# A change to a kernel

A Trainium2 kernel in raw Bass. Each change is traced through the code before it is run; then its result is given, and at the end why.

## The inputs

From the reference program:

~~~python
kernel_name = 'mk_cond_resid_d2_seqx_r2_b19722'
_drawn_inputs = setup_inputs
def setup_inputs(seed: int=0):
    np.random.seed(seed)
    _w = jnp.asarray
    def _rec_inputs():
        import jax
        import jax.numpy as jnp
        _rk = jax.random.key(seed)
        x = -0.000125 + 0.9999 * jax.random.normal(jax.random.fold_in(_rk, 1), (8, 512, 2048), jnp.float32)
        _lenS = 512 - jax.random.randint(jax.random.fold_in(_rk, 7), (8,), 0, max(1, 512 // 4) + 1, jnp.int32)
        _lenS2 = 512 - jax.random.randint(jax.random.fold_in(_rk, 8), (8,), 0, max(1, 512 // 4) + 1, jnp.int32)
        itok_B_3_7 = jax.random.randint(jax.random.fold_in(_rk, 11), (8,), 3, 8, jnp.int32)
        itok_B_0_23 = jax.random.randint(jax.random.fold_in(_rk, 12), (8,), 0, 24, jnp.int32)
        return (x, itok_B_3_7, itok_B_0_23)
    x, itok_B_3_7, itok_B_0_23 = _rec_inputs()
    def _L0_cond_setup():
        import jax, jax.numpy as jnp
        import numpy as np
        MAX_LORAS, OUT, IN = (8, 2048, 2048)
        B, S = (4, 1024)
        key = jax.random.key(seed)
        k1, k2, k3 = jax.random.split(key, 3)
        x = jax.random.normal(k1, (B, S, IN), dtype=jnp.float32)
        weight = jax.random.normal(k2, (MAX_LORAS, OUT, IN), dtype=jnp.float32) * 0.02
        adapter_ids = jax.random.randint(k3, (B,), 0, MAX_LORAS, dtype=jnp.int32)
        return {'x': x, 'weight': weight, 'adapter_ids': adapter_ids}
    _L0_cond_all = _L0_cond_setup()
    _L0_cond_in = {k: v for k, v in _L0_cond_all.items() if k in ('weight',)}
    del _L0_cond_all
    def _L1_cond_setup():
        import jax, jax.numpy as jnp
        import numpy as np
        R = 16
        ALPHA = 32
        SCALING = ALPHA / R
        SLOTS = 32
        IN_F = 2048
        OUT_F = 2048
        B, T = (8, 512)
        key = jax.random.key(seed)
        k1, k2, k3, k4, k5, k6 = jax.random.split(key, 6)
        x = jax.random.normal(k1, (B, T, IN_F), dtype=jnp.float32)
        adapter_mapping = jax.random.randint(k2, (B,), 0, SLOTS, dtype=jnp.int32)
        W = jax.random.normal(k3, (OUT_F, IN_F), dtype=jnp.float32) * 0.02
        b = jax.random.normal(k4, (OUT_F,), dtype=jnp.float32) * 0.02
        lora_As = jax.random.normal(k5, (SLOTS, IN_F, R), dtype=jnp.float32) * 0.02
        lora_Bs = jax.random.normal(k6, (SLOTS, R, OUT_F), dtype=jnp.float32) * 0.02
        return {'x': x, 'adapter_mapping': adapter_mapping, 'W': W, 'b': b, 'lora_As': lora_As, 'lora_Bs': lora_Bs}
    _L1_cond_all = _L1_cond_setup()
    _L1_cond_in = {k: v for k, v in _L1_cond_all.items() if k in ('W', 'b', 'lora_As', 'lora_Bs')}
    del _L1_cond_all
    return {'x': x, 'itok_B_3_7': itok_B_3_7, 'itok_B_0_23': itok_B_0_23, 'L0_cond_weight': _L0_cond_in['weight'], 'L1_cond_W': _L1_cond_in['W'], 'L1_cond_b': _L1_cond_in['b'], 'L1_cond_lora_As': _L1_cond_in['lora_As'], 'L1_cond_lora_Bs': _L1_cond_in['lora_Bs']}
def setup_inputs(seed=0):
    import zlib
    import numpy as np
    out = dict(_drawn_inputs(seed))
    spreads = {}
    factors = {'L1_cond_b': 5.385}
    for name, (base, spread) in spreads.items():
        noise = np.random.default_rng([zlib.crc32(name.encode()), seed]).standard_normal(out[name].shape)
        drawn = base * np.exp(spread * noise) if base else spread * noise
        out[name] = jnp.asarray(drawn.astype(out[name].dtype))
    for name, factor in factors.items():
        out[name] = (out[name] * factor).astype(out[name].dtype)
    return out
~~~

## The kernel

This version passes the check below. Parts that the changes do not touch are left out, as marked.

~~~python
from contextlib import ExitStack
import concourse.bass as bass
from concourse import mybir
P = 128
F32 = mybir.dt.float32
F32R = mybir.dt.float32r
I32 = mybir.dt.int32
ALU = mybir.AluOpType
ACT = mybir.ActivationFunctionType
LORA_SCALING = 32.0 / 16.0
A_SUM = [(2, 0, ALU.subtract), (0, 3, ALU.add), (2, 3, ALU.add), (0, None, None), (0, 1, ALU.add), (3, None, None),
         (1, 3, ALU.subtract)]
S6, S7, S1, S3, S4 = range(5)
B_SUM = [S6, S1, None, S3, None, S4, S7]
B_PLAIN = [None, None, 0, None, 3, None, None]
INTO = [((3, 1),), ((0, 1), (3, 1)), ((2, 1), (3, -1)), ((1, 1), (3, 1)), ((0, -1), (1, 1)), ((0, -1), (2, -1)),
        ((0, 1),)]
FIRST = [1, 3, 2, 0]
LAST = [6, 4, 5, 3]
BEGINS = [(S1, S4, S6), (S3,), (S7,), ()]
ADDS = [(), (S6,), (), (S1, S7)]
SUBTRACTS = [(), (), (S4,), (S3,)]
INNER = 7
IN_X = [True, False, True, False, True, True, False]
BEGIN = [True, True, False, False, False, False, True]
INNER_INTO = [0, 3, 1, 1, 3, 2, 0]
INNER_FIRST = [0, 2, 5, 1]
INNER_LAST = [6, 3, 5, 4]
PLACE = [0, 0, 0, 3, 1, 0, 2]
BANK_BEFORE = [2, 2, 2, 2, 2, 1, 3]
HAS_SUM = [False, True, True, False, True, True, False]
LOW_RANK = {(0, 4): 0, (0, 5): 4, (1, 4): 8, (1, 5): 12, (2, 0): 16, (2, 4): 20, (2, 5): 24, (3, 0): 28,
            (3, 4): 32, (3, 5): 36, (4, 0): 40, (4, 4): 44, (4, 5): 48, (5, 0): 52, (5, 5): 56, (6, 0): 60}
LOW_RANK_OF = [(3, 0), (1, 0), (1, 1), (3, 1), (0, 0), (2, 0), (2, 1), (0, 1)]
def build(nc, xT, ids0, ids1, w0T, w1T, bias, lora_a, lora_b, yT):
    NB, XC, _, KX, TOK = xT.shape
    ADAPTERS, NT, _, KT, _ = w0T.shape
    SLOTS, _, _, R = lora_a.shape
    HALF = KT // 2
    PARTS = 2
    NG = P // (2 * R)
    TILES = NB * NT
    Q = NT // 4
    OUTER = len(A_SUM)
    PER_GROUP = OUTER * INNER
    SEQ = (NB // 4) * PER_GROUP
    UNITS = OUTER * Q
    WL = 5
    BM = 7
    SPLITS = 2
    LOW = 4 * Q * 4
    XS = XC + 1
    WARM = 14
    def scratch(name, shape):
        return nc.dram_tensor(name, shape, F32, kind="Internal").ap()
    x1s = scratch("x1s", (NB, NT, P, TOK))
    xss = scratch("xss", (NB // 4, 5, 2, HALF, P, TOK))
    w1s = scratch("w1s", (PER_GROUP, Q, P, Q, P))
    hs = scratch("hs", (NB, P, TOK))
    bs = scratch("bs", (NB, 2, P, HALF * P))
    def x1_writes(n):
        quad = n % NT // HALF * 2 + n // NT % 4 // 2
        return 1 + len(BEGINS[quad] + ADDS[quad] + SUBTRACTS[quad])
    def x1_stores(n):
        return sum(x1_writes(i) for i in range(n % 2, n + 1, 2))
    def x_rows(b, c):
        place = (b * XC + c + XC - 1) % XS
        return slice(place * KX, (place + 1) * KX)
    def xc_sums(until):
        return sum(HAS_SUM[s % INNER] for s in range(until))
    def low_rank_tile(s):
        outer, j = divmod(s, INNER)
        first = LOW_RANK.get((outer % OUTER, j))
        return None if first is None else outer // OUTER * LOW + first
    def low_rank_place(i):
        group, e = divmod(i, LOW)
        quad, right = LOW_RANK_OF[e // HALF]
        row, m = divmod(e % HALF, Q)
        return group * 4 + quad % 2 * 2 + right, quad // 2 * HALF + e % HALF, quad, row * 2 + right, m
    with ExitStack() as ctx:
        def sem(name):
            return ctx.enter_context(nc.semaphore(name))
        bias_sb = ctx.enter_context(nc.sbuf_tensor("bias_sb", [P, NT], F32))
        ids_sb = ctx.enter_context(nc.sbuf_tensor("ids_sb", [1, 2, NB], I32))
        banks = [ctx.enter_context(nc.psum_tensor(f"bank{i}", [P, TOK], F32)) for i in range(8)]
        with ExitStack() as first:
            def sb1(name, shape, dt=F32):
                return first.enter_context(nc.sbuf_tensor(name, shape, dt))
            q_raw = [sb1(f"q_raw{i}", [P, 2, HALF, P]) for i in range(3)]
            sb1("q_rest", [P, 1920 - KX * TOK])
            x_raw = sb1("x_raw", [P, XS * KX, TOK])
# ... lines 92 to 108 left out
        with ExitStack() as second:
            def sb2(name, shape, dt=F32):
                return second.enter_context(nc.sbuf_tensor(name, shape, dt))
# ... lines 112 to 127 left out
        bank_y, bank_x = banks[0:4], banks[4:8]
# ... lines 129 to 149 left out
        a_hi_done = sem("a_hi_done")
        a_ready = sem("a_ready")
        b_loaded = sem("b_loaded")
        b_hi_done = sem("b_hi_done")
        b_ready = sem("b_ready")
# ... lines 155 to 159 left out
        b_stored = sem("b_stored")
# ... lines 161 to 168 left out
        bm_loaded = [sem(f"bm_loaded{i}") for i in range(BM)]
        low_rank_done = sem("low_rank_done")
# ... lines 171 to 179 left out
        acc_free = sem("acc_free")
        W_FIRST = [(0, 0), (1, 0), (0, 1), (1, 1), (0, 2), (0, 3), (1, 2), (1, 3)]
        def w_parts(n):
            return 2 * PARTS if n < 2 else PARTS
        def w_ks(n, part):
            size = KT // w_parts(n)
            return slice(part * size, (part + 1) * size)
        def w_count(n, part):
            if n < 2:
                return W_FIRST.index((n, part)) + 1
            return len(W_FIRST) + (n - 2) * PARTS + part + 1
        def w_done(n):
            return w_count(n, w_parts(n) - 1)
        def unit_quads(u):
            return [quad for quad in A_SUM[u // Q][:2] if quad is not None]
        def q_sum_count(u, step):
            return sum(len(unit_quads(i)) - 1 + 4 for i in range(u)) + (step > 0) * (len(unit_quads(u)) - 1) + (
                0, 0, 2, 3, 4)[step]
        def q_load_count(u, buf):
            return sum((v + i) % 3 == buf for v in range(u + 1) for i in range(len(unit_quads(v))))
        def piece(u, which):
            return q_raw[u % 3][:, which // 2, which % 2 * Q:(which % 2 + 1) * Q]
        def place_of(group, quad, i):
            return group * 4 + quad % 2 * 2 + i % 2, quad // 2 * HALF + i // 2 * Q
        C_LOADS = {4: (3, 3), 7: (3, 1), 11: (3, 2), 14: (0, 0), 16: (0, 3), 19: (0, 1), 22: (0, 2),
                   25: (1, 0), 28: (1, 2), 31: (1, 1), 34: (1, 3), 37: (2, 0), 40: (2, 2), 43: (2, 1), 46: (2, 3)}
        q_store = [[(0, 0), (6, 1), (5, 3)], [(1, 3), (4, 2)], [(2, 0)], [(3, 1)]]
        Q_STORES = [3, 5, 6, 7]
        block = ctx.enter_context(nc.Block())
        @block.sync
        def _(sp):
            def load_x_first(c):
                sp.dma_start(x_raw[:, x_rows(0, c)], xT[0, c]).then_inc(x_first[c], 16)
            sp.dma_start(ids_sb[:, 0, :], ids0).then_inc(ids0_loaded, 16)
            for c in range(2):
                load_x_first(c)
            sp.wait_ge(ids0_loaded, 16)
            for b in range(NB):
                adapter = sp.value_load(ids_sb[0:1, 0, b:b + 1], min_val=0, max_val=ADAPTERS - 1)
                for t in range(NT):
                    n = b * NT + t
                    s = n % 2
                    for i, (first_n, part) in enumerate(W_FIRST if n == 0 else ()):
                        ks = w_ks(first_n, part)
                        sp.dma_start(w_raw[first_n][:, ks], w0T[bass.ds(adapter, 1), first_n, :, ks]
                                     .rearrange("a p k o -> (a p) k o")).then_inc(w_first[first_n][part], 16)
                        for c in ((), (2,), (3,), (), (4, 5), (6, 7), (), ())[i]:
                            load_x_first(c)
                    if n >= 2:
                        sp.wait_ge(w_ready, w_done(n - 2))
                        for part in range(PARTS):
                            ks = w_ks(n, part)
                            sp.dma_start(w_raw[s][:, ks], w0T[bass.ds(adapter, 1), t, :, ks]
                                         .rearrange("a p k o -> (a p) k o")).then_inc(w_loaded[s][part], 16)
                    if n == 1:
                        sp.dma_start(ids_sb[:, 1, :], ids1).then_inc(ids1_loaded, 16)
                        sp.dma_start(bias_sb[:], bias).then_inc(bias_loaded, 16)
            def load_bm(i):
                b, o = low_rank_place(i)[0:2]
                sp.dma_start(bm[i % BM][:].bitcast(F32), bs[b, o // HALF, :, o % HALF * P:(o % HALF + 1) * P]
                             ).then_inc(bm_loaded[i % BM], 16)
            def load_hm(i):
                place = i // NT % 2
                sp.dma_start(hm[place][:].bitcast(F32), hs[low_rank_place(i)[0]]).then_inc(hm_loaded[place], 16)
            sp.wait_ge(q_stored, UNITS * INNER * 16)
            sp.wait_ge(x1_sum, TILES - NT + KX)
            for s in range(SEQ):
                for m in range(Q):
                    n = s * Q + m
                    if n >= WL:
                        sp.wait_ge(acc_done, n - WL + 1)
                    sp.dma_start(wl[n % WL][:, 1].bitcast(F32), w1s[s % PER_GROUP, m]).then_inc(wl_loaded[n % WL], 16)
                    if n == 2 * WL:
                        sp.wait_ge(b_stored, NB * 2 * 16)
                        for i in range(BM):
                            load_bm(i)
                        load_hm(0)
                        load_hm(NT)
                    old = low_rank_tile((n - WL) // Q) if n >= WL else None
                    if old is not None:
                        i = old + (n - WL) % Q
                        sp.wait_ge(low_rank_done, i + 1)
                        if i + BM < 2 * LOW:
                            load_bm(i + BM)
                        if (i + 1) % NT == 0 and i + 1 + NT < 2 * LOW:
                            sp.wait_ge(h_stored, NB * 16)
                            load_hm(i + 1 + NT)
            b, t = place_of(SEQ // PER_GROUP - 1, 0, INNER_INTO[INNER - 1])
            for m in range(1, Q, 2):
                sp.wait_ge(acc_free, (SEQ - 1) * Q + m + 1)
                sp.dma_start(yT[b, t + m], c0[:, INNER_INTO[INNER - 1], m]).then_inc(y0_last, 16)
            sp.wait_ge(y0_last, Q // 2 * 16)
        @block.gpsimd
        def _(pool):
            def load_x(b, c):
                pool.dma_start(x_raw[:, x_rows(b, c)], xT[b, c]).then_inc(x_loaded[c], 16)
            def load_a(b):
                slot = pool.value_load(ids_sb[0:1, 1, b:b + 1], min_val=0, max_val=SLOTS - 1)
                pool.dma_start(a_raw[:], lora_a[bass.ds(slot, 1)]
                               .rearrange("s p k r -> (s p) k r")).then_inc(a_loaded, 16)
            def load_b(b, half):
                if 2 * b + half > 0:
                    pool.wait_ge(b_ready, 2 * b + half)
                slot = pool.value_load(ids_sb[0:1, 1, b:b + 1], min_val=0, max_val=SLOTS - 1)
                for copy in range(P // R):
                    pool.dma_start(b_raw[copy * R:(copy + 1) * R, :],
                                   lora_b[bass.ds(slot, 1), :, half * HALF * P:(half + 1) * HALF * P]
                                   .rearrange("s r n -> (s r) n")).then_inc(b_loaded, 16)
            def store_b(b, half):
                pool.wait_ge(b_ready, 2 * b + half + 1)
                pool.dma_start(bs[b, half], b_mix[:].bitcast(F32)).then_inc(b_stored, 16)
            def store_h(b):
                pool.wait_ge(h_ready, (b + 1) * (NG // 2))
                pool.dma_start(hs[b], h_mix[:].bitcast(F32)).then_inc(h_stored, 16)
            def load_q(u):
                for i, quad in enumerate(unit_quads(u)):
                    buf = (u + i) % 3
                    for row in range(2):
                        tile = quad // 2 * HALF + row * Q + u % Q
                        ks = slice(quad % 2 * HALF, quad % 2 * HALF + HALF)
                        pool.dma_start(q_raw[buf][:, row], w1T[tile, :, ks]).then_inc(q_loaded[buf], 16)
            def store_q(u, step):
                if step == 0:
                    pool.wait_ge(q_loaded[u % 3], q_load_count(u, u % 3) * 2 * 16)
                pool.wait_ge(q_added, q_sum_count(u, step + 1))
                for j, which in q_store[step]:
                    pool.dma_start(w1s[u // Q * INNER + j, u % Q], piece(u, which)).then_inc(q_stored, 16)
            def load_xq(outer, q):
                group, o = divmod(outer, OUTER)
                row, right = q // 2 * Q, q % 2
                if B_SUM[o] is None:
                    source = x1s[group * 4 + B_PLAIN[o] % 2 * 2 + right,
                                 B_PLAIN[o] // 2 * HALF + row:B_PLAIN[o] // 2 * HALF + row + Q]
                else:
                    source = xss[group, B_SUM[o], right, row:row + Q]
                pool.dma_start(xq[q][:], source.rearrange("t p n -> p t n")).then_inc(xq_loaded[q], 16)
            def load_c(group, quad, i):
                b, t = place_of(group, quad, i)
                pool.dma_start(c_sum[quad][:, i], x1s[b, t:t + Q].rearrange("t p n -> p t n")
                               ).then_inc(c_loaded[quad][i], 16)
            def wl_lo(n):
                pool.wait_ge(wl_hi_done, n + 1)
                w = wl[n % WL]
                pool.tensor_tensor(w[:, 1], w[:, 1].bitcast(F32), w[:, 0].bitcast(F32), ALU.subtract
                                   ).then_inc(wl_ready, 1)
# ... lines 325 to 330 left out
            for b in range(NB):
                for t in range(NT):
                    n = b * NT + t
                    s = n % 2
                    quad = t // HALF * 2 + b % 4 // 2
                    pool.wait_ge(x1_sum, n + 1)
                    if n == TILES - 1:
                        load_c(0, 3, 0)
                    pool.dma_start(x1s[b, t], x1_raw[s][:]).then_inc(x1_stored[s], 16)
                    for i in BEGINS[quad]:
                        pool.dma_start(xss[b // 4, i, b % 2, t % HALF], x1_raw[s][:]).then_inc(x1_stored[s], 16)
                    for i in ADDS[quad]:
                        pool.dma_start(xss[b // 4, i, b % 2, t % HALF], x1_raw[s][:],
                                       accum_op=ALU.add).then_inc(x1_stored[s], 16)
                    for i in SUBTRACTS[quad]:
                        negatives += 1
                        pool.wait_ge(x1_neg_done, negatives)
                        pool.dma_start(xss[b // 4, i, b % 2, t % HALF], x1_neg[s][:],
                                       accum_op=ALU.add).then_inc(x1_stored[s], 16)
                    if t % KX == KX - 1:
                        next_b, next_c = divmod(b * XC + t // KX + XS, XC)
                        if next_b < NB:
                            load_x(next_b, next_c)
                    if t in (0, 6):
                        load_b(b, t // 6)
                    if t in (4, 10):
                        store_b(b, t // 10)
                    if t == 3 and b < NB - 1:
                        pool.wait_ge(a_ready, (b + 1) * NG)
                        load_a(b + 1)
                    if t == 1 and b > 0:
                        store_h(b - 1)
                    if n < UNITS * 4:
                        u, step = divmod(n, 4)
                        store_q(u, step)
                        if step == 1 and u + 1 < UNITS:
                            pool.wait_ge(q_stored, u * INNER * 16)
                            load_q(u + 1)
# ... lines 369 to 380 left out
            for n in range(3, SEQ * Q + 13):
# ... lines 382 to 384 left out
                outer, j = divmod(s, INNER)
                if step == 3 and s >= 0:
                    if outer < SEQ // INNER - 1 and j in (3, 4, 5):
                        pool.wait_ge(xc_ready, (s + 2) * SPLITS)
                        for q in ((1, 3), (0,), (2,))[j - 3]:
                            load_xq(outer + 1, q)
                if n == 10:
                    store_h(NB - 1)
                if n == 17:
                    pool.wait_ge(h_stored, NB * 16)
                    pool.wait_ge(b_stored, NB * 2 * 16)
                    for i in range(2):
                        pool.wait_ge(x1_stored[i], x1_stores(TILES - 2 + i) * 16)
                if n in C_LOADS:
                    load_c(0, *C_LOADS[n])
                if step == 1 and s >= 1:
                    for done, load in ((s - 1, False), (s - 3, True)):
                        if not 0 <= done < SEQ:
                            continue
                        done_outer, done_j = divmod(done, INNER)
                        group, o = divmod(done_outer, OUTER)
                        i = INNER_INTO[done_j]
                        for quad, _ in INTO[o]:
                            if LAST[quad] == o and INNER_LAST[i] == done_j:
                                b, t = place_of(group, quad, i)
                                if load and group == 0:
                                    pool.wait_ge(y_stored[quad][i], 16)
                                    load_c(1, quad, i)
                                if not load and done < SEQ - 1:
                                    pool.wait_ge(acc_free, (done + 1) * Q)
                                    pool.dma_start(yT[b, t:t + Q].rearrange("t p n -> p t n"), c_sum[quad][:, i]
                                                   ).then_inc(y_stored[quad][i], 16)
            for quad in range(4):
                for i in range(4):
                    last = LAST[quad] == OUTER - 1 and INNER_LAST[i] == INNER - 1
                    pool.wait_ge(y_stored[quad][i], (1 if last else 2) * 16)
        @block.scalar
        def _(act):
            def w_hi_part(n, part):
                s = n % 2
                if n < 2:
                    act.wait_ge(w_first[n][part], 16)
                else:
                    act.wait_ge(w_loaded[s][part], n // 2 * 16)
                ks = w_ks(n, part)
                act.activation(w_hi[s][:, ks], w_raw[s][:, ks], ACT.Copy).then_inc(w_hi_done, 1)
            def x_hi_part(b, c):
                if b == 0:
                    act.wait_ge(x_first[c], 16)
                else:
                    act.wait_ge(x_loaded[c], b * 16)
                act.activation(x_hi[:, c * KX:(c + 1) * KX, :], x_raw[:, x_rows(b, c), :],
                               ACT.Copy).then_inc(x_hi_done, 1)
            def a_hi(b):
                act.wait_ge(a_loaded, (b + 1) * 16)
                for g in range(NG):
                    act.activation(a_mix[:, :, g, 0:R], a_raw[:], ACT.Copy).then_inc(a_hi_done, 1)
            def h_hi(b):
                act.wait_ge(h_done, b + 1)
                if b > 0:
                    act.wait_ge(h_stored, b * 16)
                act.activation(h_mix[:], h_sum[:], ACT.Copy).then_inc(h_hi_done, 1)
            def b_hi(b, half):
                act.wait_ge(b_loaded, (2 * b + half + 1) * 16 * (P // R))
                if b + half > 0:
                    act.wait_ge(b_stored, (2 * b + half) * 16)
                act.activation(b_mix[:], b_raw[:], ACT.Copy, scale=LORA_SCALING).then_inc(b_hi_done, 1)
            def x1_hi_part(n):
                s = n % 2
                act.wait_ge(x1_sum, n + 1)
                if n >= 2:
                    old_b, old_t = divmod(n - 2, NT)
                    if old_t < NT - 1:
                        act.wait_ge(h_part, old_b * (NT - 1) + old_t + 1)
                    else:
                        act.wait_ge(h_done, old_b + 1)
                act.activation(x1_hi[s][:], x1_raw[s][:], ACT.Copy).then_inc(x1_hi_done, 1)
                if n % NT >= HALF:
                    act.wait_ge(x1_stored[s], x1_stores(n - 2) * 16)
                    act.activation(x1_neg[s][:], x1_raw[s][:], ACT.Copy, scale=-1.0).then_inc(x1_neg_done, 1)
            def wl_hi(n):
                act.wait_ge(wl_loaded[n % WL], (n // WL + 1) * 16)
                if n >= WL:
                    act.wait_ge(acc_done, n - WL + 1)
                act.activation(wl[n % WL][:, 0], wl[n % WL][:, 1].bitcast(F32), ACT.Copy).then_inc(wl_hi_done, 1)
            def xc_hi(s, h):
                ks = slice(h * (Q // SPLITS), (h + 1) * (Q // SPLITS))
                place = PLACE[s % INNER]
                if s >= 2:
                    act.wait_ge(acc_done, (s - 1) * Q)
                if HAS_SUM[s % INNER]:
                    act.wait_ge(term_done, xc_sums(s) * SPLITS + h + 1)
                else:
                    act.wait_ge(xq_loaded[place], (s // INNER + 1) * 16)
                act.activation(xc[s % 2][:, 0, ks], xq[place][:, ks], ACT.Copy).then_inc(xc_hi_done, 1)
            for c in range(XC):
                x_hi_part(0, c)
# ... lines 482 to 488 left out
            for b in range(NB):
                for t in range(NT):
# ... lines 491 to 508 left out
                    if n == TILES - 4:
                        act.wait_ge(x1_sum, TILES - HALF + KX)
                        for h in range(SPLITS):
                            xc_hi(0, h)
# ... lines 513 to 517 left out
            for n in range(3, SEQ * Q):
                s, m = divmod(n, Q)
                wl_hi(n)
                if m >= 2 and s + 1 < SEQ:
                    xc_hi(s + 1, m - 2)
                if n == 4:
                    h_hi(NB - 1)
            b, t = place_of(SEQ // PER_GROUP - 1, 0, INNER_INTO[INNER - 1])
            for m in range(0, Q, 2):
# ... lines 527 to 530 left out
        def _(dve):
            def w_lo_part(n, part):
                s = n % 2
                ks = w_ks(n, part)
                dve.wait_ge(w_hi_done, w_count(n, part))
                dve.tensor_tensor(w_lo[s][:, ks], w_raw[s][:, ks], w_hi[s][:, ks].bitcast(F32),
                                  ALU.subtract).then_inc(w_ready, 1)
            def x_lo_part(b, c):
                ks = slice(c * KX, (c + 1) * KX)
                dve.wait_ge(x_hi_done, b * XC + c + 1)
                dve.tensor_tensor(x_lo[:, ks, :], x_raw[:, x_rows(b, c), :], x_hi[:, ks, :].bitcast(F32),
                                  ALU.subtract).then_inc(x_ready, 1)
            def a_lo(b):
                for g in range(NG):
                    dve.wait_ge(a_hi_done, b * NG + g + 1)
                    dve.tensor_tensor(a_mix[:, :, g, R:2 * R], a_raw[:], a_mix[:, :, g, 0:R].bitcast(F32),
                                      ALU.subtract).then_inc(a_ready, 1)
            def h_lo(b):
                dve.wait_ge(h_hi_done, b + 1)
                for g in range(1, NG, 2):
                    rows = slice(g * 2 * R, (g + 1) * 2 * R)
                    dve.tensor_tensor(h_mix[rows, :], h_sum[rows, :], h_mix[rows, :].bitcast(F32),
                                      ALU.subtract).then_inc(h_ready, 1)
            def b_lo(b, half):
                dve.wait_ge(b_hi_done, 2 * b + half + 1)
                dve.scalar_tensor_tensor(out=b_mix[P // 2:P, :], in0=b_raw[P // 2:P, :], scalar=LORA_SCALING,
                                         in1=b_mix[P // 2:P, :].bitcast(F32), op0=ALU.mult,
                                         op1=ALU.subtract).then_inc(b_ready, 1)
            def add_low_rank(i, bank):
                b, o, quad, inner, m = low_rank_place(i)
                dve.wait_ge(low_rank_done, i + 1)
                dve.wait_ge(c_loaded[quad][inner], (i // LOW + 1) * 16)
                tile = c_sum[quad][:, inner, m]
                dve.scalar_tensor_tensor(out=tile, in0=bank[:], scalar=bias_sb[:, o:o + 1], in1=tile, op0=ALU.add,
                                         op1=ALU.add).then_inc(low_rank_added, 1)
            def sum_q(u, step):
                a = [piece(u, which) for which in range(4)]
# ... lines 568 to 574 left out
                if step == 1:
# ... lines 576 to 578 left out
                    dve.wait_ge(q_added, q_sum_count(u, 1) + 1)
                    dve.tensor_tensor(a[2], a[0], a[2], ALU.subtract).then_inc(q_added, 1)
                if step == 2:
                    dve.wait_ge(q_added, q_sum_count(u, 2))
                    dve.tensor_tensor(a[0], a[3], a[0], ALU.subtract).then_inc(q_added, 1)
                if step == 3:
                    dve.wait_ge(q_added, q_sum_count(u, 3))
                    dve.tensor_tensor(a[1], a[1], a[0], ALU.subtract).then_inc(q_added, 1)
            def add_terms(s, h):
                if s >= SEQ or not HAS_SUM[s % INNER]:
                    return
                j, loads = s % INNER, (s // INNER + 1) * 16
                ks = slice(h * (Q // SPLITS), (h + 1) * (Q // SPLITS))
                into = xq[PLACE[j]][:, ks]
                if j == 1:
                    dve.wait_ge(xq_loaded[1], loads)
                    dve.wait_ge(xc_ready, (s - 1) * SPLITS + h + 1)
                    dve.tensor_tensor(into, xq[1][:, ks], into, ALU.subtract).then_inc(term_done, 1)
                if j in (2, 4):
                    dve.wait_ge(xq_loaded[3], loads)
                    dve.wait_ge(xc_ready, (s - 1) * SPLITS + h + 1)
                    dve.tensor_tensor(into, xq[3][:, ks], into, ALU.subtract).then_inc(term_done, 1)
                if j == 5:
                    dve.wait_ge(xq_loaded[2], loads)
                    dve.tensor_tensor(into, xq[2][:, ks], into, ALU.subtract).then_inc(term_done, 1)
            def xc_lo(s, h):
                if s >= SEQ:
                    return
                ks = slice(h * (Q // SPLITS), (h + 1) * (Q // SPLITS))
                dve.wait_ge(xc_hi_done, s * SPLITS + h + 1)
                dve.tensor_tensor(xc[s % 2][:, 1, ks], xq[PLACE[s % INNER]][:, ks], xc[s % 2][:, 0, ks].bitcast(F32),
                                  ALU.subtract).then_inc(xc_ready, 1)
            dve.memset(x_lo[:, KT - 2:].bitcast(F32), 0.0).then_inc(zeros_ready, 1)
            for c in range(XC):
# ... lines 613 to 622 left out
            for b in range(NB):
                for t in range(NT):
# ... lines 625 to 638 left out
                    dve.tensor_tensor(x1_lo[s][:], x1_raw[s][:], x1_hi[s][:].bitcast(F32),
                                      ALU.subtract).then_inc(x1_ready, 1)
                    if t == NT - 1 and b < NB - 1:
                        x_lo_part(b + 1, XC - 1)
# ... lines 643 to 655 left out
            for h in range(SPLITS):
                xc_lo(1, h)
            h_lo(NB - 1)
            for h in range(SPLITS):
                add_terms(2, h)
            dve.wait_ge(bias_loaded, 16)
            for s in range(SEQ):
                outer, j = divmod(s, INNER)
                group, o = divmod(outer, OUTER)
                i = INNER_INTO[j]
                bank = bank_x if IN_X[j] else bank_y
                first_low = low_rank_tile(s)
                for m in range(Q):
                    dve.wait_ge(acc_done, s * Q + m + 1)
                    if s > 0:
                        dve.wait_ge(acc_free, (s - 1) * Q + m + 1)
                    for quad, sign in INTO[o]:
                        tile = c_sum[quad][:, i, m]
                        if m == 0 and FIRST[quad] == o and INNER_FIRST[i] == j:
                            dve.wait_ge(c_loaded[quad][i], (group + 1) * 16)
                        if sign > 0:
                            op = dve.tensor_tensor(tile, bank[m][:], tile, ALU.add)
                        else:
                            op = dve.tensor_tensor(tile, tile, bank[m][:], ALU.subtract)
                    op.then_inc(acc_free, 1)
                    if first_low is not None:
                        dve.wait_ge(acc_free, s * Q + m + 1)
                        add_low_rank(first_low + m, bank_y[m])
                    if s > 0 and m in (0, 1):
                        xc_lo(s + 1, m)
                    if m == Q - 1 and s > 0:
                        for h in range(SPLITS):
                            add_terms(s + 2, h)
        @block.tensor
        def _(pe):
            def add_h(n):
                b, t, s = n // NT, n % NT, n % 2
                pe.wait_ge(x1_ready, n + 1)
                if t == 0:
                    pe.wait_ge(a_ready, (b + 1) * NG)
                    if b > 0:
                        pe.wait_ge(h_ready, b * (NG // 2))
                a_k = a_mix[:, t, :, :].rearrange("p q r -> p (q r)")
                pe.matmul(h_sum[:], a_k, x1_hi[s][:], start=(t == 0), stop=False)
                mm = pe.matmul(h_sum[:], a_k, x1_lo[s][:], start=False, stop=(t == NT - 1))
                mm.then_inc(h_done if t == NT - 1 else h_part, 1)
            def add_first(n, k):
                b, t, s = n // NT, n % NT, n % 2
                size = KT // w_parts(n)
                if k % size == 0:
                    pe.wait_ge(w_ready, w_count(n, k // size))
                if t == 0 and k % KX == 0:
                    pe.wait_ge(x_ready, b * XC + k // KX + 1)
                pe.matmul(sums[s][:], w_hi[s][:, k, :], x_hi[:, k, :], start=(k == 0), stop=False)
                pe.matmul(sums[s][:], w_hi[s][:, k, :], x_lo[:, k, :], start=False, stop=False)
                mm = pe.matmul(sums[s][:], w_lo[s][:, k, :], x_hi[:, k, :], start=False, stop=(k == KT - 1))
                if k == KT - 1:
                    mm.then_inc(tile_done, 1)
                elif t == NT - 1 and k % KX == KX - 1:
                    mm.then_inc(x_free, 1)
            pe.wait_ge(zeros_ready, 1)
            for i in range(WARM):
                mm = pe.matmul(banks[7][:], x_lo[:, KT - 2, 0:P], x_lo[:, KT - 1, :], start=(i == 0),
                               stop=(i == WARM - 1))
            mm.then_inc(zeros_used, 1)
            for b in range(NB):
                for t in range(NT):
                    n = b * NT + t
                    s = n % 2
                    if n >= 2:
                        pe.wait_ge(x1_sum, n - 1)
                        for k in range(KT):
                            add_first(n, k)
                    if n == 1:
# ... lines 730 to 733 left out
                        for i in range(2):
                            for k in range(HALF, KT):
                                add_first(i, k)
                    if n > 0:
                        add_h(n - 1)
            for s in range(SEQ):
                outer, j = divmod(s, INNER)
                bank = bank_x if IN_X[j] else bank_y
                first_low, before = low_rank_tile(s), low_rank_tile(s - 1)
                for m in range(Q):
                    n = s * Q + m
                    w, x = wl[n % WL], xc[s % 2]
                    if s >= BANK_BEFORE[j]:
                        pe.wait_ge(acc_free, (s - BANK_BEFORE[j]) * Q + m + 1)
                    if s == 1 and m == 2:
                        pe.wait_ge(h_ready, NB * (NG // 2))
                    if j in (1, 6) and before is not None:
                        pe.wait_ge(low_rank_added, before + m + 1)
                    pe.wait_ge(wl_hi_done, n + 1)
                    for p, (w_part, x_part) in enumerate(((0, 0), (1, 0), (0, 1)) if m == 0 else
                                                         ((0, 0), (0, 1), (1, 0))):
                        if w_part == 1:
                            pe.wait_ge(wl_ready, n + 1)
                        for k in range(Q):
                            if m == 0 and k % (Q // SPLITS) == 0 and p != 1:
                                pe.wait_ge((xc_hi_done, xc_ready)[x_part], s * SPLITS + k // (Q // SPLITS) + 1)
                            mm = pe.matmul(bank[m][:], w[:, w_part, k, :], x[:, x_part, k, :],
                                           start=(p == 0 and k == 0 and BEGIN[j]), stop=(p == 2 and k == Q - 1),
                                           skip_group_check=not BEGIN[j])
                    mm.then_inc(acc_done, 1)
                    if n == 0:
                        add_h(TILES - 1)
                    if first_low is not None:
                        i = first_low + m
                        if j == 5 and before is not None:
                            pe.wait_ge(low_rank_added, before + m + 1)
                        elif s > 0:
                            pe.wait_ge(acc_free, (s - 1) * Q + m + 1)
                        pe.wait_ge(hm_loaded[i // NT % 2], (i // NT // 2 + 1) * 16)
                        pe.wait_ge(bm_loaded[i % BM], (i // BM + 1) * 16)
                        pe.matmul(bank_y[m][:], bm[i % BM][:], hm[i // NT % 2][:], start=True, stop=True
                                  ).then_inc(low_rank_done, 1)
def kernel(x, itok_B_3_7, itok_B_0_23, L0_cond_weight, L1_cond_W, L1_cond_b, L1_cond_lora_As, L1_cond_lora_Bs):
    import numpy as np
    import concourse.bacc as bacc
    from concourse.bass_utils import run_bass_kernel_spmd
    nb, tok, d = x.shape
    nt, kt, kx = d // P, d // P, 2
    c = np.ascontiguousarray
    arrays = {
        "xT": c(x.reshape(nb, tok, kt // kx, kx, P).transpose(0, 2, 4, 3, 1)),
        "ids0": c(itok_B_3_7.reshape(1, nb)),
        "ids1": c(itok_B_0_23.reshape(1, nb)),
        "w0T": c(L0_cond_weight.reshape(-1, nt, P, kt, P).transpose(0, 1, 4, 3, 2)),
        "w1T": c(L1_cond_W.reshape(nt, P, kt, P).transpose(0, 3, 2, 1)),
        "bias": c(L1_cond_b.reshape(nt, P).T),
        "lora_a": c(L1_cond_lora_As.reshape(-1, kt, P, L1_cond_lora_As.shape[2]).transpose(0, 2, 1, 3)),
        "lora_b": c(L1_cond_lora_Bs),
    }
    nc = bacc.Bacc("TRN2", target_bir_lowering=False, num_devices=1, dynamic_dma_scratch_size=4096)
    args = [nc.dram_tensor(name, a.shape, mybir.dt.from_np(a.dtype), kind="ExternalInput").ap()
            for name, a in arrays.items()]
    yT = nc.dram_tensor("yT", (nb, nt, P, tok), F32, kind="ExternalOutput").ap()
    build(nc, *args, yT)
    r = run_bass_kernel_spmd(nc, [arrays], core_ids=[0])
    return c(r.results[0]["yT"].reshape(nb, d, tok).transpose(0, 2, 1))
~~~

## The check

Each version is built for the chip and then run in the instruction-level simulator with its race detector on. The run must end, and the outputs must be finite and agree with the reference within bounds. A version can fail by a data race, a semaphore race, a deadlock, NaN or inf, wrong values, a read of memory that it has not written, or a refusal by the build. The simulator fills memory that was never written with NaN and refuses most reads of bytes that still belong to an earlier tile.

## Change 1, to the kernel above

~~~diff
--- before.py
+++ after.py
@@ -39,6 +39,8 @@
     HALF = KT // 2
     PARTS = 2
     NG = P // (2 * R)
+    A_HI = NG + NG // 2
+    ROWS = P // 2
     TILES = NB * NT
     Q = NT // 4
     OUTER = len(A_SUM)
@@ -57,7 +59,7 @@
     xss = scratch("xss", (NB // 4, 5, 2, HALF, P, TOK))
     w1s = scratch("w1s", (PER_GROUP, Q, P, Q, P))
     hs = scratch("hs", (NB, P, TOK))
-    bs = scratch("bs", (NB, 2, P, HALF * P))
+    bs = scratch("bs", (NB, 2, HALF // 2, P, P))
     def x1_writes(n):
         quad = n % NT // HALF * 2 + n // NT % 4 // 2
         return 1 + len(BEGINS[quad] + ADDS[quad] + SUBTRACTS[quad])
@@ -234,10 +236,10 @@
                     if n == 1:
                         sp.dma_start(ids_sb[:, 1, :], ids1).then_inc(ids1_loaded, 16)
                         sp.dma_start(bias_sb[:], bias).then_inc(bias_loaded, 16)
-            def load_bm(i):
-                b, o = low_rank_place(i)[0:2]
-                sp.dma_start(bm[i % BM][:].bitcast(F32), bs[b, o // HALF, :, o % HALF * P:(o % HALF + 1) * P]
-                             ).then_inc(bm_loaded[i % BM], 16)
+            def load_bm(pair):
+                b, o = low_rank_place(2 * pair)[0:2]
+                sp.dma_start(bm[pair % BM][:].bitcast(F32), bs[b, o // HALF, o % HALF // 2]
+                             ).then_inc(bm_loaded[pair % BM], 16)
             def load_hm(i):
                 place = i // NT % 2
                 sp.dma_start(hm[place][:].bitcast(F32), hs[low_rank_place(i)[0]]).then_inc(hm_loaded[place], 16)
@@ -250,17 +252,17 @@
                         sp.wait_ge(acc_done, n - WL + 1)
                     sp.dma_start(wl[n % WL][:, 1].bitcast(F32), w1s[s % PER_GROUP, m]).then_inc(wl_loaded[n % WL], 16)
                     if n == 2 * WL:
-                        sp.wait_ge(b_stored, NB * 2 * 16)
+                        sp.wait_ge(b_stored, NB * 4 * 16)
                         for i in range(BM):
                             load_bm(i)
                         load_hm(0)
                         load_hm(NT)
                     old = low_rank_tile((n - WL) // Q) if n >= WL else None
-                    if old is not None:
+                    if old is not None and (n - WL) % 2 == 1:
                         i = old + (n - WL) % Q
                         sp.wait_ge(low_rank_done, i + 1)
-                        if i + BM < 2 * LOW:
-                            load_bm(i + BM)
+                        if i // 2 + BM < LOW:
+                            load_bm(i // 2 + BM)
                         if (i + 1) % NT == 0 and i + 1 + NT < 2 * LOW:
                             sp.wait_ge(h_stored, NB * 16)
                             load_hm(i + 1 + NT)
@@ -279,15 +281,19 @@
                                .rearrange("s p k r -> (s p) k r")).then_inc(a_loaded, 16)
             def load_b(b, half):
                 if 2 * b + half > 0:
-                    pool.wait_ge(b_ready, 2 * b + half)
+                    pool.wait_ge(b_ready, (2 * b + half) * 2)
                 slot = pool.value_load(ids_sb[0:1, 1, b:b + 1], min_val=0, max_val=SLOTS - 1)
                 for copy in range(P // R):
                     pool.dma_start(b_raw[copy * R:(copy + 1) * R, :],
                                    lora_b[bass.ds(slot, 1), :, half * HALF * P:(half + 1) * HALF * P]
                                    .rearrange("s r n -> (s r) n")).then_inc(b_loaded, 16)
             def store_b(b, half):
-                pool.wait_ge(b_ready, 2 * b + half + 1)
-                pool.dma_start(bs[b, half], b_mix[:].bitcast(F32)).then_inc(b_stored, 16)
+                pool.wait_ge(b_ready, (2 * b + half + 1) * 2)
+                for i in range(2):
+                    rows = slice(i * ROWS, (i + 1) * ROWS)
+                    pool.dma_start(bs[b, half, :, rows].rearrange("q p n -> p q n"),
+                                   b_mix[rows, :].bitcast(F32).rearrange("p (q i n) -> p q i n", i=2, n=P)[:, :, i]
+                                   ).then_inc(b_stored, 16)
             def store_h(b):
                 pool.wait_ge(h_ready, (b + 1) * (NG // 2))
                 pool.dma_start(hs[b], h_mix[:].bitcast(F32)).then_inc(h_stored, 16)
@@ -356,7 +362,7 @@
                     if t in (4, 10):
                         store_b(b, t // 10)
                     if t == 3 and b < NB - 1:
-                        pool.wait_ge(a_ready, (b + 1) * NG)
+                        pool.wait_ge(a_ready, (b + 1) * (NG // 2))
                         load_a(b + 1)
                     if t == 1 and b > 0:
                         store_h(b - 1)
@@ -392,7 +398,7 @@
                     store_h(NB - 1)
                 if n == 17:
                     pool.wait_ge(h_stored, NB * 16)
-                    pool.wait_ge(b_stored, NB * 2 * 16)
+                    pool.wait_ge(b_stored, NB * 4 * 16)
                     for i in range(2):
                         pool.wait_ge(x1_stored[i], x1_stores(TILES - 2 + i) * 16)
                 if n in C_LOADS:
@@ -439,6 +445,8 @@
                 act.wait_ge(a_loaded, (b + 1) * 16)
                 for g in range(NG):
                     act.activation(a_mix[:, :, g, 0:R], a_raw[:], ACT.Copy).then_inc(a_hi_done, 1)
+                for g in range(1, NG, 2):
+                    act.activation(a_mix[:, :, g, R:2 * R], a_raw[:], ACT.Copy).then_inc(a_hi_done, 1)
             def h_hi(b):
                 act.wait_ge(h_done, b + 1)
                 if b > 0:
@@ -447,7 +455,7 @@
             def b_hi(b, half):
                 act.wait_ge(b_loaded, (2 * b + half + 1) * 16 * (P // R))
                 if b + half > 0:
-                    act.wait_ge(b_stored, (2 * b + half) * 16)
+                    act.wait_ge(b_stored, (2 * b + half) * 2 * 16)
                 act.activation(b_mix[:], b_raw[:], ACT.Copy, scale=LORA_SCALING).then_inc(b_hi_done, 1)
             def x1_hi_part(n):
                 s = n % 2
@@ -541,21 +549,23 @@
                 dve.tensor_tensor(x_lo[:, ks, :], x_raw[:, x_rows(b, c), :], x_hi[:, ks, :].bitcast(F32),
                                   ALU.subtract).then_inc(x_ready, 1)
             def a_lo(b):
-                for g in range(NG):
-                    dve.wait_ge(a_hi_done, b * NG + g + 1)
+                dve.wait_ge(a_hi_done, (b + 1) * A_HI)
+                for g in range(0, NG, 2):
                     dve.tensor_tensor(a_mix[:, :, g, R:2 * R], a_raw[:], a_mix[:, :, g, 0:R].bitcast(F32),
                                       ALU.subtract).then_inc(a_ready, 1)
             def h_lo(b):
                 dve.wait_ge(h_hi_done, b + 1)
                 for g in range(1, NG, 2):
-                    rows = slice(g * 2 * R, (g + 1) * 2 * R)
+                    rows = slice(g * 2 * R, g * 2 * R + R)
                     dve.tensor_tensor(h_mix[rows, :], h_sum[rows, :], h_mix[rows, :].bitcast(F32),
                                       ALU.subtract).then_inc(h_ready, 1)
             def b_lo(b, half):
                 dve.wait_ge(b_hi_done, 2 * b + half + 1)
-                dve.scalar_tensor_tensor(out=b_mix[P // 2:P, :], in0=b_raw[P // 2:P, :], scalar=LORA_SCALING,
-                                         in1=b_mix[P // 2:P, :].bitcast(F32), op0=ALU.mult,
-                                         op1=ALU.subtract).then_inc(b_ready, 1)
+                for first in range(0, P, ROWS):
+                    rows = slice(first, first + R)
+                    dve.scalar_tensor_tensor(out=b_mix[rows, :], in0=b_raw[rows, :], scalar=LORA_SCALING,
+                                             in1=b_mix[rows, :].bitcast(F32), op0=ALU.mult,
+                                             op1=ALU.subtract).then_inc(b_ready, 1)
             def add_low_rank(i, bank):
                 b, o, quad, inner, m = low_rank_place(i)
                 dve.wait_ge(low_rank_done, i + 1)
@@ -678,9 +688,10 @@
                         else:
                             op = dve.tensor_tensor(tile, tile, bank[m][:], ALU.subtract)
                     op.then_inc(acc_free, 1)
-                    if first_low is not None:
+                    if first_low is not None and m % 2 == 1:
                         dve.wait_ge(acc_free, s * Q + m + 1)
-                        add_low_rank(first_low + m, bank_y[m])
+                        for place in (m - 1, m):
+                            add_low_rank(first_low + place, bank_y[place])
                     if s > 0 and m in (0, 1):
                         xc_lo(s + 1, m)
                     if m == Q - 1 and s > 0:
@@ -692,7 +703,7 @@
                 b, t, s = n // NT, n % NT, n % 2
                 pe.wait_ge(x1_ready, n + 1)
                 if t == 0:
-                    pe.wait_ge(a_ready, (b + 1) * NG)
+                    pe.wait_ge(a_ready, (b + 1) * (NG // 2))
                     if b > 0:
                         pe.wait_ge(h_ready, b * (NG // 2))
                 a_k = a_mix[:, t, :, :].rearrange("p q r -> p (q r)")
@@ -763,16 +774,19 @@
                     mm.then_inc(acc_done, 1)
                     if n == 0:
                         add_h(TILES - 1)
-                    if first_low is not None:
+                    if first_low is not None and m % 2 == 1:
                         i = first_low + m
                         if j == 5 and before is not None:
                             pe.wait_ge(low_rank_added, before + m + 1)
                         elif s > 0:
                             pe.wait_ge(acc_free, (s - 1) * Q + m + 1)
                         pe.wait_ge(hm_loaded[i // NT % 2], (i // NT // 2 + 1) * 16)
-                        pe.wait_ge(bm_loaded[i % BM], (i // BM + 1) * 16)
-                        pe.matmul(bank_y[m][:], bm[i % BM][:], hm[i // NT % 2][:], start=True, stop=True
-                                  ).then_inc(low_rank_done, 1)
+                        pair = i // 2
+                        pe.wait_ge(bm_loaded[pair % BM], (pair // BM + 1) * 16)
+                        for half in range(2):
+                            rows = slice(half * ROWS, (half + 1) * ROWS)
+                            pe.matmul(bank_y[m - 1 + half][:], bm[pair % BM][rows], hm[i // NT % 2][rows],
+                                      start=True, stop=True).then_inc(low_rank_done, 1)
 def kernel(x, itok_B_3_7, itok_B_0_23, L0_cond_weight, L1_cond_W, L1_cond_b, L1_cond_lora_As, L1_cond_lora_Bs):
     import numpy as np
     import concourse.bacc as bacc
~~~

### Trace

1. Hunks in order.
- New constants: A_HI = 4 + 2 = 6, ROWS = 64 (R = 16, NG = 4, NT = 16, HALF = 8, Q = 4, LOW = 64, BM = 7).
- `bs` becomes (NB, 2, 4, P, P): one 128x128 tile per pair of output tiles.
- `load_bm` loads by pair; SP's `b_stored` wait becomes 512; refills happen on odd m.
- `load_b` and `store_b` double the `b_ready` counts; `store_b` issues two DMAs.
- Pool's `a_ready` wait becomes (b+1)*2; its `b_stored` wait becomes 512.
- `a_hi` adds two ACT copies; `b_hi` doubles its `b_stored` wait.
- `a_lo` covers even g only; `h_lo` covers 16 rows; `b_lo` does two 16-row ops.
- DVE adds low-rank results in pairs at odd m.
- PE: `a_ready` count, and two K=64 matmuls into `bank_y[m-1]` and `bank_y[m]`.

2. Layout of h. `a_mix` columns per group g are (first R, second R). Even g: (hi, lo). Odd g: (hi, hi), the second from the new ACT copy. So `h_sum` rows 0-15 = xA_hi, 16-31 = xA_lo, 32-47 = xA_hi, 48-63 = xA_hi, repeated at 64-127. `h_hi` rounds all rows. `h_lo` for g = 1, 3 replaces rows 32-47 and 96-111 by the residual. `h_mix` per half: hi(hA), hi(hAlo), lo(hA), hi(hA).

3. Layout of b. `b_raw` holds 8 copies of B. `b_hi` writes Bhi in all rows. `b_lo` overwrites rows 0-15 and 64-79 with Blo = 2*raw − hi. Per half: Blo, Bhi, Bhi, Bhi. The sum over 64 rows is Blo·hi(hA) + Bhi·hi(hAlo) + Bhi·lo(hA) + Bhi·hi(hA). That is the full product less lo-by-lo terms, so the values hold. Start partitions 0, 64, 32, 96 are quadrant starts, and both inputs of each op start at the same partition.

4. Layout of `bs`. The columns of `b_mix` split as (q i n), so tile index within the half is 2q+i. DMA i writes rows i*64.. of `bs[b, half, q]` from tile 2q+i. Both sides are [64, 4, 128], partition first, last dim contiguous. The two DMAs write disjoint rows. `load_bm(pair)` uses i = 2*pair; o%8 = e%8 is even, and q = o%8//2. Pair 0: e = 0, quad 3, b = 2, o = 8, reads `bs[2, 1, 0]`; rows 0-63 are tile 8, rows 64-127 tile 9. Tiles 2p and 2p+1 share e//8, hence the same b.

5. `a_hi_done` and `a_ready`. Six increments per batch; `a_lo` waits for (b+1)*6, so every ACT write precedes it. Two `a_ready` increments per batch match (b+1)*2 in Pool and PE. Are the ACT reads of `a_raw` finished before `load_a(b+1)`? The `a_ready` count follows `a_hi_done` = 6(b+1), which closes it. The new ACT writes hit columns disjoint from the first four. The call sites of `a_hi`, with the waits against PE's reads of `a_mix`, are left out.

6. `b_ready` and `b_stored`. Two increments per (b, half): `store_b(0,0)` waits 2, `load_b(0,1)` waits 2, `store_b(7,1)` waits 32. `b_stored` gains 32 per store, total 16*32 = 512 = NB*4*16. Can `b_hi`'s wait of (2b+half)*32 be met by later increments? The store for (b, half) needs `b_ready`, which needs this `b_hi`, so the wait equals the full count issued so far. No ambiguity arises.

7. `bm` slots. There are 64 pairs in all. The initial load covers pairs 0-6. For s = 4 (first 0): m = 1 gives i = 1, waits `low_rank_done` ≥ 2, loads pair 7 into slot 0. m = 3 gives i = 3, waits 4, loads pair 8 into slot 1. Last: i = 113, pair 56, loads 63; i = 115 gives 57+7 = 64, not < 64. PE waits (pair//7+1)*16 per slot, with one DMA in flight per slot. A count of i+1 covers both matmuls of the pair, since the Trainium skill, "TensorE: Matmul & The Clock Gate", states that matmuls start and finish in program order. The parity `(n - WL) % 2` equals m%2 because Q = 4.

8. `hm` reload. (i+1)%16 == 0 means i = 15, 31, ..., all odd with m = 3, so the new condition keeps them. Both matmuls of a pair share i//16.

9. PSUM, row tiles. The two matmuls use row tiles 0 and 64 and write different banks, `bank_y[m-1]` and `bank_y[m]`. The Trainium skill, "PSUM — Partial Sum Buffer", warns that different row tiles must not write one bank at once. Pair m = 1 uses banks 0, 1 and pair m = 3 uses 2, 3. Low-rank steps are j = 0, 4, 5, all with IN_X true, so the neighbouring main matmuls write `bank_x`. With j = 4 then 5, the same bank is reused only after `low_rank_added`. Each matmul has start=True, N = 512, K = 64, with lhsT and rhs starting at the same partition.

10. Is `bank_y[m-1]` free when PE writes it one step later? For j = 4, step s−1 (j = 3) used `bank_y`; PE waits `acc_free` ≥ (s−1)*4+m+1, which covers m−1 and m. For j = 0, step s−1 is j = 6, also `bank_y`, same wait. For j = 5 with `before`, the wait `low_rank_added` ≥ before+m+1 covers both places; s = 5, m = 1 waits 2. For (5,5), `before` is None and the last `bank_y` use was j = 3, covered by `acc_free`. Does the low-rank write destroy a running sum? After j = 3 the next `bank_y` step is j = 6 with BEGIN true; after j = 6 and j = 0 comes j = 1 with BEGIN true. Nothing live is lost.

11. Next writer of `bank_y`. At j = 1, 6 PE waits `low_rank_added` ≥ before+m+1. m = 0 waits for place 0, added at DVE step (s−1, 1). Could PE write bank 0 while DVE reads bank 1? Those are different banks. Every j = 4 entry, (0..4, 4), has a j = 5 entry after it, so no low-rank result is overwritten unguarded.

12. Deadlock. DVE at (s,1) waits `low_rank_done` ≥ first+1 and first+2. PE issues both right after main (s,1), needing only step s−1 results, `bm` and `hm`. The `bm` refill for pair p is issued at SP step n+5 of pair p−7, well earlier. `low_rank_added` still rises in index order.

13. DVE neighbours on `c_sum`. The wait `acc_free` ≥ s*4+m+1 precedes both adds and covers the m−1 add too. The two adds touch columns m−1 and m, disjoint. Place m−1 is now added later, and a next access to that tile in step s+1 comes after waits on `acc_done` and on `acc_free` ≥ s*4+m. For m = 0 of s+1 that wait does not itself cover the intervening ops (s,2), (s,3). Is the same tile touched? s = 4 adds to quad 3, inner 0, while step 5 has i = 2. (0,5) adds inner 2 of quad 3 and step 6 has i = 0. (1,4) adds quad 1, while INTO[1] is 0, 3. (2,0) adds quad 1, (2,4) quad 3 inner 1, step i = 2. (2,5) adds inner 3, next i = 0. (3,0), (3,4) add quad 0, (3,5) quad 2, INTO[3] is 1, 3. (4,0), (4,4), (4,5) add quad 2, INTO[4] is 0, 1. (5,0), (5,5), (6,0) add quad 0; inner 1 against i = 3, inner 1 of e = 56 (quad 0, right 1) against i = 0, inner 3 at (6,0) against i = 3 at j = 1, m = 0. That last add, place 0, issues at (s,1); (s+1,1) waits `acc_free` ≥ s*4+2 and (s+1,0) ≥ s*4+1, neither after it. A check of INTO[6] = ((0,1),) confirms quad 0. e = 60: 60//8 = 7, LOW_RANK_OF[7] = (0,1), row = 4//4 = 1, inner = 3. PE's j = 1 matmul waits `low_rank_added` ≥ before+m+1, and DVE waits `acc_done` of it, which orders the pair.

14. Weighing. No fault was found in counts, layout or ordering. The riskiest new access is the K=64 pair writing `bank_y[m-1]` late, closed by `pe.wait_ge(acc_free, (s - 1) * Q + m + 1)` and the `low_rank_added` waits. Residual risk lies in the builder's handling of 64-row float32r operands and in the left-out call sites. The version is expected to pass.

Verdict before the run: it passes the check (chance of passing: 80 in 100).

### Result

The version passed the check. It also gave the right result on a Trainium2 chip.

## Why change 1 passed

A near version failed with a data race:

~~~text
RaceCondition: Single-core race (core 0)
WRITE(c3) without proper synchronization with prior op READ(c3) that updates y_stored3_1 to 16, but this WRITE only waited on y_stored3_1 >= 0. The prior op is SDMA packets on SWDGE queue 0 (qPoolDynamic) engines 0,1,2,3,4,5,6,7,8,9,10,11,12,13,14,15 (#1006 on engine 0).
Prior Instruction I-4464 :  PL DMACopy wait:S[acc_free]>=100 out=[dt.float32@yT_set+3670016:[[512, 128], [65536, 4], [1, 512]]] in=[dt.float32@c3_set+2048:[[8192, 128], [512, 4], [1, 512]]] queue=qPoolDynamic mode=Copy oob_is_err=True cce_op=AluOpType.bypass single_packet=False ant_dge_precooked=False  update:S[y_stored3_1]+=16
[cut]
~~~

From that version to this one:

~~~diff
--- before.py
+++ after.py
@@ -691,6 +691,6 @@
                     if first_low is not None and m % 2 == 1:
                         dve.wait_ge(acc_free, s * Q + m + 1)
-                        for i in (m - 1, m):
-                            add_low_rank(first_low + i, bank_y[i])
+                        for place in (m - 1, m):
+                            add_low_rank(first_low + place, bank_y[place])
                     if s > 0 and m in (0, 1):
                         xc_lo(s + 1, m)
~~~

The most fragile place is the new DVE loop `for place in (m - 1, m)`, which sits inside the scope of `i = INNER_INTO[j]`. The rule comes from the code. `tile = c_sum[quad][:, i, m]` needs `i` unchanged for all four m. Pool stores a block after `acc_free` ≥ `(done + 1) * Q` because the group's last write to that block has then finished. The name `place` leaves `i` intact.

The near version looped on `i`. After m = 1, `i` was 1, so m = 2 and 3 accumulated into inner 1.

The message's store waits `acc_free>=100`, so done = 24 (outer 3, j = 3), where `LAST[3]` = 3 and `INNER_LAST[1]` = 3. `c3_set+2048` is inner 1, and `yT_set+3670016` is tile 56 (b = 3, t = 8). Step 25 is `(3, 4)` in `LOW_RANK`, with `INNER_INTO[4]` = 3 and quad 3 in `INTO[3]`. Its m = 2 add into `c_sum[3][:, 1, 2]` is likely the racing write; the message is cut before naming it. No printed DVE line waits on `y_stored`.

Both the add and the store stand in the passing kernel, where that add goes to inner 3, disjoint from the store. The misplaced adds would also give wrong sums on a chip (not run).

The trace in hindsight. Steps 5–11 decided it; no step checked that `place` spares `i`.

Step 9, "neighbouring main matmuls write `bank_x`": after m = 3 at j = 0 and 5 the next writes `bank_y[0]`.

Steps 1 and 7, refills "on odd m" and `(n - WL) % 2` "equals m%2": this holds for `(n - WL) % Q`, the m of the step being released. With `WL` = 5, SP's own loop `m` is even at each refill.

Step 13, recounted:
- "(2,4) quad 3 inner 1": quad 1, inner 3.
- "(2,5) adds inner 3": quad 3, inner 1.
- (3,0) "quad 0": quad 3, inner 3.
- "(3,5) quad 2": quad 0.
- (5,0) "quad 0": quad 2, inner 3.

So (3,0) and (5,0) also share a tile with the next step, and the `low_rank_added` then `acc_done` chain found for (6,0) orders them.

Steps 2, 3 and 5 rested on left-out dtypes or call sites. The build and the chip run settle the 64-row operand doubt.

To carry over. When a change adds an inner loop to an unrolled engine program, check that its loop variable does not rebind a name, such as `i = INNER_INTO[j]`, that later trips of the enclosing loop use to index a tile.
